# A change to a kernel

A Trainium2 kernel in raw Bass. Each change is traced through the code before it is run; then its result is given, and at the end why.

## The inputs

From the reference program:

~~~python
kernel_name = 'mk_rec_standalone_d1_rec_r8_55eb64'
_drawn_inputs = setup_inputs
def setup_inputs(seed: int=0):
    np.random.seed(seed)
    _w = jnp.asarray
    def _rec_inputs():
        import jax
        import jax.numpy as jnp
        _rk = jax.random.key(seed)
        r_x = -0.000849101 + 1.0004 * jax.random.normal(jax.random.fold_in(_rk, 1), (512, 39, 16), jnp.float32)
        return r_x
    r_x = _rec_inputs()
    def _L0_rec_setup():
        import jax, jax.numpy as jnp
        import numpy as np
        LAYER_SIZES = [128, 128, 128]
        F0 = 39
        D = 16
        B = 256
        key = jax.random.key(seed)
        ks = jax.random.split(key, 4)
        field_nums = [F0, LAYER_SIZES[0] // 2, LAYER_SIZES[1] // 2]
        x = jax.random.normal(ks[0], (B, F0, D), dtype=jnp.float32)
        W0 = jax.random.normal(ks[1], (F0 * field_nums[0], LAYER_SIZES[0]), dtype=jnp.float32) * 0.05
        W1 = jax.random.normal(ks[2], (F0 * field_nums[1], LAYER_SIZES[1]), dtype=jnp.float32) * 0.05
        W2 = jax.random.normal(ks[3], (F0 * field_nums[2], LAYER_SIZES[2]), dtype=jnp.float32) * 0.05
        b0 = jnp.zeros((LAYER_SIZES[0],), jnp.float32)
        b1 = jnp.zeros((LAYER_SIZES[1],), jnp.float32)
        b2 = jnp.zeros((LAYER_SIZES[2],), jnp.float32)
        return {'x': x, 'W0': W0, 'W1': W1, 'W2': W2, 'b0': b0, 'b1': b1, 'b2': b2}
    _L0_rec_all = _L0_rec_setup()
    _L0_rec_in = {k: v for k, v in _L0_rec_all.items() if k in ('W0', 'W1', 'W2', 'b0', 'b1', 'b2')}
    del _L0_rec_all
    return {'r_x': r_x, 'L0_rec_W0': _L0_rec_in['W0'], 'L0_rec_W1': _L0_rec_in['W1'], 'L0_rec_W2': _L0_rec_in['W2'], 'L0_rec_b0': _L0_rec_in['b0'], 'L0_rec_b1': _L0_rec_in['b1'], 'L0_rec_b2': _L0_rec_in['b2']}
def setup_inputs(seed=0):
    import zlib
    import numpy as np
    out = dict(_drawn_inputs(seed))
    spreads = {'L0_rec_b0': (0.0, 0.308), 'L0_rec_b1': (0.0, 0.481), 'L0_rec_b2': (0.0, 0.486)}
    factors = {}
    for name, (base, spread) in spreads.items():
        noise = np.random.default_rng([zlib.crc32(name.encode()), seed]).standard_normal(out[name].shape)
        drawn = base * np.exp(spread * noise) if base else spread * noise
        out[name] = jnp.asarray(drawn.astype(out[name].dtype))
    for name, factor in factors.items():
        out[name] = (out[name] * factor).astype(out[name].dtype)
    return out
~~~

## The kernel

This version passes the check below.

~~~python
from contextlib import ExitStack
import concourse.bass as bass
from concourse import mybir
F32 = mybir.dt.float32
F32R = mybir.dt.float32r
ALU = mybir.AluOpType
ACT = mybir.ActivationFunctionType
AX_X = mybir.AxisListType.X
FIELDS = 39
DIM = 16
BATCH = 512
SIZE = 128
HALF = SIZE // 2
COLS = BATCH * DIM
N = 512
BLOCKS = COLS // N
PAIRS = BLOCKS // 2
BB = N // DIM
SHIFTS = FIELDS // 2 + 1
PER = 3
T0 = -(-SHIFTS // PER)
P0 = PER * FIELDS
P0_LAST = (SHIFTS - PER * (T0 - 1)) * FIELDS
T12 = -(-FIELDS // 2)
G = 2
TILES = (T0, T12, T12)
KINDS = ("WPWP", "PWPWPPVPPV", "PPWPVPPWPV")
G12 = len(KINDS[1])
SCHEDULE = "111112100122221001212222"
SCHEDULE_1 = "112222222111000011111222"
WHOLE_RING, RAW_RING, HI_RING, LO_RING = 4, 4, 6, 4
V_LAG = 2
XREP_AT = 5
RELU0_AT = 21
RELU1_AT = 0
RELU2_AT = 3
SUM1_AT = 7
SUM2_AT = 8
assert KINDS[1][-1] == KINDS[2][-1] == "V"
def steps(schedule):
    seen, full = [0, 0, 0], []
    for c in schedule:
        layer = int(c)
        full.append((layer, seen[layer], KINDS[layer][seen[layer]]))
        seen[layer] += 1
    assert seen == [len(k) for k in KINDS]
    return full
STEP = steps(SCHEDULE)
STEP_1 = steps(SCHEDULE_1)
def order(j):
    if isinstance(j, int):
        return [e for e in (STEP_1 if j == 1 else STEP) if 0 <= j + (1, 0, -1)[e[0]] < BLOCKS]
    return STEP
def before(kinds, j, pos):
    here = sum(e[2] in kinds for e in order(j)[:pos])
    if isinstance(j, int):
        return here + sum(e[2] in kinds for i in range(-1, j) for e in order(i))
    return before(kinds, 1, 0) + (j - 1) * sum(e[2] in kinds for e in STEP) + here
def tiles_of(layer, g):
    return range(G * g, min(G * g + G, TILES[layer]))
def rows_of(layer, t):
    if layer == 0:
        return P0 if t < T0 - 1 else P0_LAST
    return 128
def weight_places():
    place, n = {}, {"split": 0, "whole": 0}
    for layer, g, kind in sorted(STEP):
        for t in tiles_of(layer, g):
            if kind != "W":
                place[layer, t] = n["split"]
                n["split"] += 1
            elif layer:
                place[layer, t] = n["whole"]
                n["whole"] += 1
            else:
                place[layer, t] = t
    return place, n["split"], n["whole"]
PLACE, N_SPLIT, N_WHOLE = weight_places()
SPLIT_TILES = [[t for l, g, k in sorted(STEP) if l == layer and k != "W" for t in tiles_of(l, g)]
               for layer in range(3)]
SPLIT_FROM = [PLACE[layer, ts[0]] for layer, ts in enumerate(SPLIT_TILES)]
SPLIT_COUNT = [len(ts) for ts in SPLIT_TILES]
SPLIT0 = [(PLACE[0, tiles_of(0, g)[0]], tiles_of(0, g)) for g, k in enumerate(KINDS[0]) if k != "W"]
SPLIT2_BEFORE = (1, 6)
ASIDE = 6
assert len(SPLIT0) > 0 and SPLIT_COUNT[1] <= 16 and SPLIT_COUNT[2] <= 16
def cin(nc, x, x0, w0a, w0b, w1, w2, w_rest, b, out):
    with ExitStack() as ctx:
        def sb(name, shape, dt=F32):
            return ctx.enter_context(nc.sbuf_tensor(name, shape, dt))
        def psum(name, shape):
            return ctx.enter_context(nc.psum_tensor(name, shape, F32))
        def sem(name):
            return ctx.enter_context(nc.semaphore(name))
        w0 = sb("w0", [P0, T0, SIZE])
        w_whole = sb("w_whole", [128, N_WHOLE, SIZE])
        w_hi = sb("w_hi", [128, N_SPLIT, SIZE], F32R)
        w_lo = sb("w_lo", [128, N_SPLIT, SIZE], F32R)
        bias = sb("bias", [128, 3])
        xfirst = sb("xfirst", [128, 1 + T0, N])
        xshift = xfirst[0:P0, 1:1 + T0, :]
        xwide = sb("xwide", [128, 2, T12, N])
        z_whole = sb("z_whole", [128, WHOLE_RING, G, N])
        z_raw = sb("z_raw", [128, RAW_RING, G, N])
        z_hi = sb("z_hi", [128, HI_RING, G, N], F32R)
        z_lo = sb("z_lo", [128, LO_RING, G, N], F32R)
        direct = sb("direct", [128, 2, N])
        last = sb("last", [128, N])
        sums01 = sb("sums01", [128, BATCH])
        sums2 = sb("sums2", [128, BATCH])
        acc = [psum(f"acc{l}", [128, N]) for l in range(3)]
        h = [psum("h0", [128, N]), psum("h1", [128, N])]
        xrep_psum = psum("xrep_psum", [128, N])
        z_psum = psum("z_psum", [128, G, N])
        stage = [None, xwide[:, 1, T12 - 4:T12, :].rearrange("p a (b s) -> p (a b) s", s=SIZE),
                 xwide[:, 1, T12 - 8:T12 - 4, :].rearrange("p a (b s) -> p (a b) s", s=SIZE)]
        w0t = direct[:].rearrange("p a (b s) -> p (a b) s", s=SIZE)[0:P0, 0:T0, :]
        w0_in = sem("w0_in")
        w0_folded = sem("w0_folded")
        w_staged = [None, sem("w1_staged"), sem("w2_staged")]
        w_whole_in = sem("w_whole_in")
        w_hi_made = sem("w_hi_made")
        w_lo_made = sem("w_lo_made")
        w1_lo_made = sem("w1_lo_made")
        bias_in = sem("bias_in")
        xfirst_in = sem("xfirst_in")
        xfirst_head_in = sem("xfirst_head_in")
        xw_in = [[sem(f"xw_in{p}_{g}") for g in range(G12)] for p in range(2)]
        made = {k: sem(f"z_made_{k}") for k in "WPV"}
        hi_made = sem("hi_made")
        lo_made = {"P": sem("lo_made_P"), "V": sem("lo_made_V")}
        whole_used = sem("whole_used")
        split_used = sem("split_used")
        xrep_ready = sem("xrep_ready")
        h_ready = [sem("h0_ready"), sem("h1_ready")]
        acc_read = [sem(f"acc_read{l}") for l in range(3)]
        summed = sem("summed")
        out_sent = sem("out_sent")
        def step_of(pair, par):
            return 2 * pair + 1 + par
        def slot(kinds, pair, par, pos, ring):
            j = step_of(pair, par)
            return before(kinds, j if isinstance(j, int) else 3 + par, pos) % ring
        for kinds, ring in (("W", WHOLE_RING), ("P", RAW_RING), ("PV", HI_RING), ("PV", LO_RING)):
            assert 2 * sum(e[2] in kinds for e in STEP) % ring == 0
        def place_of(j, layer):
            return [e[:2] for e in order(j)].index((layer, len(KINDS[layer]) - 1))
        def made_all(j, layer):
            kind = KINDS[layer][-1]
            return made[kind], before(kind, j, place_of(j, layer)) + 1
        def ready(eng, semaphore, value):
            if not isinstance(value, int) or value > 0:
                eng.wait_ge(semaphore, value)
        def take(eng, z, hi, lo, layer, g):
            n = len(tiles_of(layer, g))
            rows = P0 if layer == 0 else 128
            if layer and g == G12 - 1:
                under = slice(HALF, 128)
                eng.tensor_tensor(lo[:, 0:n - 1, :], z[:, 0:n - 1, :], hi[:, 0:n - 1, :].bitcast(F32), ALU.subtract)
                return eng.tensor_tensor(hi[under, n - 1, :], z[under, n - 1, :], hi[under, n - 1, :].bitcast(F32),
                                         ALU.subtract)
            return eng.tensor_tensor(lo[0:rows, 0:n, :], z[0:rows, 0:n, :], hi[0:rows, 0:n, :].bitcast(F32),
                                     ALU.subtract)
        block = ctx.enter_context(nc.Block())
        @block.sync
        def _(sp):
            def load_first(j, landed, slots=range(1 + T0)):
                src = bass.AP(x0.tensor, x0.offset + 128 * (1 + T0) * N * j + N * slots[0],
                              [[(1 + T0) * N, 128], [1, len(slots) * N]])
                sp.dma_start(xfirst[:, slots[0]:slots[-1] + 1, :], src).then_inc(landed, 16)
            def load_wide(j, half, g):
                src = bass.AP(x.tensor, x.offset + 128 * T12 * N * j + 128 * G * N * g, [[G * N, 128], [1, G * N]])
                sp.dma_start(xwide[:, half, G * g:G * (g + 1), :], src).then_inc(xw_in[half][g], 16)
            def refill(pair, par):
                j = step_of(pair, par)
                for pos, (layer, g, kind) in enumerate(order(j)):
                    if layer == 0 and g == len(KINDS[0]) - 1 and not (isinstance(j, int) and j + 2 >= BLOCKS):
                        sp.wait_ge(*made_all(j, 0))
                        load_first(j + 2, xfirst_in)
                    if layer == 2 and not (isinstance(j, int) and j + 1 >= BLOCKS):
                        sp.wait_ge(made[kind], before(kind, j, pos) + 1)
                        load_wide(j + 1, par, g)
            sp.dma_start(w0[:], w0a).then_inc(w0_in, 16)
            sp.dma_start(w0t, w0b).then_inc(w0_in, 16)
            load_first(0, xfirst_head_in, range(0, 1 + 2 * G))
            load_first(0, xfirst_in, range(1 + 2 * G, 1 + T0))
            sp.dma_start(bias[:], b).then_inc(bias_in, 16)
            sp.dma_start(stage[1][:, 0:SPLIT_COUNT[1], :], w1).then_inc(w_staged[1], 16)
            for g in range(ASIDE):
                load_wide(0, 0, g)
                if g == 0:
                    sp.dma_start(w_whole[:], w_rest).then_inc(w_whole_in, 16)
            sp.wait_ge(*made_all(-1, 0))
            load_first(1, xfirst_in)
            sp.dma_start(stage[2][:, 0:SPLIT_COUNT[2], :], w2).then_inc(w_staged[2], 16)
            for g in range(ASIDE, G12):
                load_wide(0, 0, g)
            for g in range(ASIDE):
                load_wide(1, 1, g)
            sp.wait_ge(*made_all(0, 0))
            load_first(2, xfirst_in)
            sp.wait_ge(w1_lo_made, 1)
            sp.wait_ge(w_lo_made, len(SPLIT0) + 1)
            for g in range(ASIDE, G12):
                load_wide(1, 1, g)
            for par in range(2):
                refill(0, par)
            with sp.Fori(1, PAIRS - 2) as pair:
                for par in range(2):
                    refill(pair, par)
            for par in range(2):
                refill(PAIRS - 2, par)
            done = BATCH - BB
            sp.wait_ge(summed, 2 * BLOCKS - 1)
            sp.dma_start(out[0:HALF, :], sums01[HALF:SIZE, :]).then_inc(out_sent, 16)
            sp.dma_start(out[HALF:SIZE, :], sums01[0:HALF, :]).then_inc(out_sent, 16)
            sp.dma_start(out[SIZE:2 * SIZE, 0:done], sums2[:, 0:done]).then_inc(out_sent, 16)
            sp.wait_ge(summed, 2 * BLOCKS)
            sp.dma_start(out[SIZE:2 * SIZE, done:BATCH], sums2[:, done:BATCH]).then_inc(out_sent, 16)
            sp.wait_ge(out_sent, 64)
        @block.vector
        def _(dve):
            def products(pair, par, pos):
                j = step_of(pair, par)
                layer, g, kind = order(j)[pos]
                n = len(tiles_of(layer, g))
                rows = P0 if layer == 0 else 128
                if layer == 0:
                    first = isinstance(j, int) and j == -1
                    if g == 0:
                        dve.wait_ge(xrep_ready, j + 2)
                    if first and g == 0:
                        dve.wait_ge(xfirst_head_in, 16)
                    elif g == (2 if first else 0):
                        dve.wait_ge(xfirst_in, 16 * (j + 2))
                    in0 = xrep_psum[0:P0, None, :].to_broadcast([P0, n, N])
                    in1 = xshift[:, G * g:G * g + n, :]
                elif layer == 1:
                    if g == 0:
                        dve.wait_ge(h_ready[0], 2 * (j + 1))
                    dve.wait_ge(xw_in[1 - par][g], 16 * (pair + par + 1))
                    in0 = h[0][:, None, :].to_broadcast([128, n, N])
                    in1 = xwide[:, 1 - par, G * g:G * g + n, :]
                else:
                    if g == 0:
                        dve.wait_ge(h_ready[1], 2 * j)
                    in0 = h[1][:, None, :].to_broadcast([128, n, N])
                    in1 = xwide[:, par, G * g:G * g + n, :]
                number = before(kind, j, pos)
                if kind == "W":
                    ready(dve, whole_used, number - WHOLE_RING + 1)
                    dst = z_whole[0:rows, slot("W", pair, par, pos, WHOLE_RING), 0:n, :]
                elif kind == "P":
                    ready(dve, lo_made["P"], number - RAW_RING + 1)
                    dst = z_raw[0:rows, slot("P", pair, par, pos, RAW_RING), 0:n, :]
                else:
                    ready(dve, lo_made["V"], number)
                    dst = z_psum[0:rows, 0:n, :]
                nc.vector.tensor_tensor(dst, in0, in1, ALU.mult).then_inc(made[kind], 1)
            def subtract(pair, par, pos):
                j = step_of(pair, par)
                layer, g, _ = order(j)[pos]
                number = before("PV", j, pos)
                dve.wait_ge(hi_made, number + 1)
                ready(dve, split_used, number - LO_RING + 1)
                take(nc.vector, z_psum,
                     z_hi[:, slot("PV", pair, par, pos, HI_RING)],
                     z_lo[:, slot("PV", pair, par, pos, LO_RING)], layer, g).then_inc(lo_made["V"], 1)
            def sum_direct(j, half):
                dve.wait_ge(acc_read[1], j + 1)
                nc.vector.tensor_reduce(sums01[:, bass.ds(BB * j, BB)],
                                        direct[:, half, :].rearrange("p (b d) -> p b d", d=DIM),
                                        AX_X, ALU.add).then_inc(summed, 1)
            def sum_last(j):
                dve.wait_ge(acc_read[2], j + 1)
                nc.vector.tensor_reduce(sums2[:, bass.ds(BB * j, BB)],
                                        last[:].rearrange("p (b d) -> p b d", d=DIM),
                                        AX_X, ALU.add).then_inc(summed, 1)
            def step(pair, par):
                j = step_of(pair, par)
                late = []
                if (not isinstance(j, int) or j > 0) and order(j - 1)[-1][2] == "V":
                    late.append((V_LAG - 1, pair + par - 1, 1 - par, len(order(j - 1)) - 1))
                for pos, (layer, g, kind) in enumerate(order(j)):
                    while late and (kind == "V" or pos > late[0][0]):
                        subtract(*late.pop(0)[1:])
                    if pos == SUM1_AT and not (isinstance(j, int) and j < 1):
                        sum_direct(j - 1, par)
                    if pos == SUM2_AT and not (isinstance(j, int) and j < 2):
                        sum_last(j - 2)
                    products(pair, par, pos)
                    if kind == "V":
                        late.append((pos + V_LAG, pair, par, pos))
                for p in late[:-1] if order(j)[-1][2] == "V" else late:
                    subtract(*p[1:])
            dve.wait_ge(w0_in, 32)
            nc.vector.tensor_tensor(w0[:], w0[:], w0t, ALU.add).then_inc(w0_folded, 1)
            for pos in range(len(order(-1))):
                products(-1, 0, pos)
            a, n = SPLIT_FROM[1], SPLIT_COUNT[1]
            dve.wait_ge(w_hi_made, len(SPLIT0) + 1)
            nc.vector.tensor_tensor(w_lo[:, a:a + n, :], stage[1][:, 0:n, :], w_hi[:, a:a + n, :].bitcast(F32),
                                    ALU.subtract).then_inc(w1_lo_made, 1)
            step(-1, 1)
            for par in range(2):
                step(0, par)
            with dve.Fori(1, PAIRS - 1) as pair:
                for par in range(2):
                    step(pair, par)
            for par in range(2):
                step(PAIRS - 1, par)
            subtract(PAIRS - 1, 1, len(order(BLOCKS)) - 1)
            sum_last(BLOCKS - 1)
        @block.gpsimd
        def _(pool):
            def subtract(pair, par, pos):
                j = step_of(pair, par)
                layer, g, _ = order(j)[pos]
                number = before("PV", j, pos)
                pool.wait_ge(hi_made, number + 1)
                ready(pool, split_used, number - LO_RING + 1)
                take(nc.gpsimd, z_raw[:, slot("P", pair, par, pos, RAW_RING)],
                     z_hi[:, slot("PV", pair, par, pos, HI_RING)],
                     z_lo[:, slot("PV", pair, par, pos, LO_RING)], layer, g).then_inc(lo_made["P"], 1)
            def step(pair, par):
                j = step_of(pair, par)
                for pos, (layer, g, kind) in enumerate(order(j)):
                    if (layer, g) == SPLIT2_BEFORE and isinstance(j, int) and j == 0:
                        split(stage[2][:, 0:SPLIT_COUNT[2], :], SPLIT_FROM[2], SPLIT_COUNT[2], 128, len(SPLIT0) + 2)
                    if kind == "P":
                        subtract(pair, par, pos)
            def split(raw, a, n, rows, hi_count):
                pool.wait_ge(w_hi_made, hi_count)
                nc.gpsimd.tensor_tensor(w_lo[0:rows, a:a + n, :], raw, w_hi[0:rows, a:a + n, :].bitcast(F32),
                                        ALU.subtract).then_inc(w_lo_made, 1)
            for i, (a, ts) in enumerate(SPLIT0):
                split(w0[:, ts[0]:ts[-1] + 1, :], a, len(ts), P0, i + 1)
            for par in range(2):
                step(-1, par)
            for par in range(2):
                step(0, par)
            with pool.Fori(1, PAIRS - 1) as pair:
                for par in range(2):
                    step(pair, par)
            for par in range(2):
                step(PAIRS - 1, par)
        @block.tensor
        def _(pe):
            def contract(pair, par, pos):
                j = step_of(pair, par)
                layer, g, kind = order(j)[pos]
                ts = tiles_of(layer, g)
                last_g = g == len(KINDS[layer]) - 1
                dst = acc[layer][:, :]
                number = before(kind, j, pos)
                def matmul(w, z, t, first, final):
                    rows = rows_of(layer, t)
                    return nc.tensor.matmul(dst, w[0:rows, PLACE[layer, t], :], z[0:rows, t - G * g, :],
                                            start=first and t == 0,
                                            stop=final and t == TILES[layer] - 1)
                if g == 0:
                    if layer == 2 and isinstance(j, int) and j == 1:
                        pe.wait_ge(w_lo_made, len(SPLIT0) + 1)
                    ready(pe, acc_read[layer], j + (1, 0, -1)[layer])
                if kind == "W":
                    pe.wait_ge(made["W"], number + 1)
                    z = z_whole[:, slot("W", pair, par, pos, WHOLE_RING)]
                    for t in ts:
                        mm = matmul(w0 if layer == 0 else w_whole, z, t, True, True)
                    mm.then_inc(whole_used, 1)
                    return
                if isinstance(j, int) and j == -1:
                    pe.wait_ge(w_lo_made, len(SPLIT0))
                pe.wait_ge(hi_made, before("PV", j, pos) + 1)
                hi = z_hi[:, slot("PV", pair, par, pos, HI_RING)]
                stacked = ts[-1] if layer and last_g else None
                ts = [t for t in ts if t != stacked]
                for t in ts:
                    matmul(w_hi, hi, t, True, False)
                for t in ts:
                    matmul(w_lo, hi, t, False, False)
                pe.wait_ge(lo_made[kind], number + 1)
                lo = z_lo[:, slot("PV", pair, par, pos, LO_RING)]
                for t in ts:
                    mm = matmul(w_hi, lo, t, False, stacked is None)
                if stacked is not None:
                    matmul(w_hi, hi, stacked, False, False)
                    mm = matmul(w_lo, hi, stacked, False, True)
                mm.then_inc(split_used, 1)
            def step(pair, par):
                for pos in range(len(order(step_of(pair, par)))):
                    contract(pair, par, pos)
            pe.wait_ge(w0_folded, 1)
            step(-1, 0)
            pe.wait_ge(w_whole_in, 16)
            pe.wait_ge(w1_lo_made, 1)
            step(-1, 1)
            for par in range(2):
                step(0, par)
            with pe.Fori(1, PAIRS - 1) as pair:
                for par in range(2):
                    step(pair, par)
            for par in range(2):
                step(PAIRS - 1, par)
        @block.scalar
        def _(act):
            def high_part(pair, par, pos):
                j = step_of(pair, par)
                layer, g, kind = order(j)[pos]
                n = len(tiles_of(layer, g))
                rows = P0 if layer == 0 else 128
                act.wait_ge(made[kind], before(kind, j, pos) + 1)
                ready(act, split_used, before("PV", j, pos) - HI_RING + 1)
                if kind == "P":
                    src = z_raw[0:rows, slot("P", pair, par, pos, RAW_RING), 0:n, :]
                else:
                    src = z_psum[0:rows, 0:n, :]
                nc.scalar.copy(z_hi[0:rows, slot("PV", pair, par, pos, HI_RING), 0:n, :], src).then_inc(hi_made, 1)
            def relu(dst, src, layer, rows):
                return nc.scalar.activation(dst, src, ACT.Relu, bias=bias[rows, layer:layer + 1])
            def wait_acc(layer, j):
                if KINDS[layer][-1] == "W":
                    act.wait_ge(whole_used, before("W", j, place_of(j, layer)) + 1)
                else:
                    act.wait_ge(split_used, before("PV", j, place_of(j, layer)) + 1)
            def copy_xrep(j):
                if isinstance(j, int) and j == -1:
                    act.wait_ge(xfirst_head_in, 16)
                else:
                    act.wait_ge(xfirst_in, 16 * (j + 2))
                if not isinstance(j, int) or j >= 0:
                    act.wait_ge(*made_all(j - 1, 0))
                nc.scalar.copy(xrep_psum[0:P0, :], xfirst[0:P0, 0, :]).then_inc(xrep_ready, 1)
            def relu0(j, half):
                wait_acc(0, j)
                if not isinstance(j, int) or j >= 0:
                    act.wait_ge(*made_all(j, 1))
                a = acc[0]
                relu(h[0][0:HALF, :], a[0:HALF, :], 0, slice(0, HALF)).then_inc(h_ready[0], 1)
                relu(h[0][HALF:, :], a[0:HALF, :], 0, slice(0, HALF)).then_inc(h_ready[0], 1)
                relu(direct[HALF:, half, :], a[HALF:, :], 0, slice(HALF, SIZE)).then_inc(acc_read[0], 1)
            def relu1(j, half):
                wait_acc(1, j - 1)
                if not isinstance(j, int) or j > 1:
                    act.wait_ge(*made_all(j - 1, 2))
                a = acc[1]
                relu(h[1][0:HALF, :], a[HALF:, :], 1, slice(HALF, SIZE)).then_inc(h_ready[1], 1)
                relu(h[1][HALF:, :], a[HALF:, :], 1, slice(HALF, SIZE)).then_inc(h_ready[1], 1)
                relu(direct[0:HALF, half, :], a[0:HALF, :], 1, slice(0, HALF)).then_inc(acc_read[1], 1)
            def relu2(j):
                wait_acc(2, j - 1)
                relu(last[:], acc[2][:, :], 2, slice(0, SIZE)).then_inc(acc_read[2], 1)
            def step(pair, par):
                j = step_of(pair, par)
                def has(low, high):
                    return not isinstance(j, int) or low <= j <= high
                for pos, (layer, g, kind) in enumerate(order(j)):
                    if (layer, g) == (0, 0) if isinstance(j, int) and j == 0 else \
                            pos == XREP_AT and has(0, BLOCKS - 2):
                        copy_xrep(j)
                    if pos == RELU0_AT and has(1, BLOCKS - 2):
                        relu0(j, par)
                    if pos == RELU1_AT and has(1, BLOCKS):
                        relu1(j, par)
                    if pos == RELU2_AT and has(2, BLOCKS):
                        relu2(j)
                    if isinstance(j, int) and j == 0 and (layer, g) == SPLIT2_BEFORE:
                        split_layer(2)
                    if kind != "W":
                        high_part(pair, par, pos)
                if isinstance(j, int) and j == 0:
                    relu0(j, par)
            def split(raw, a, n, rows):
                nc.scalar.copy(w_hi[0:rows, a:a + n, :], raw).then_inc(w_hi_made, 1)
            def split_layer(layer):
                act.wait_ge(w_staged[layer], 16)
                split(stage[layer][:, 0:SPLIT_COUNT[layer], :], SPLIT_FROM[layer], SPLIT_COUNT[layer], 128)
            copy_xrep(-1)
            act.wait_ge(w0_folded, 1)
            for a, ts in SPLIT0:
                split(w0[:, ts[0]:ts[-1] + 1, :], a, len(ts), P0)
            for pos, (_, _, kind) in enumerate(order(-1)):
                if kind != "W":
                    high_part(-1, 0, pos)
            split_layer(1)
            act.wait_ge(bias_in, 16)
            relu0(-1, 0)
            step(-1, 1)
            for par in range(2):
                step(0, par)
            with act.Fori(1, PAIRS - 1) as pair:
                for par in range(2):
                    step(pair, par)
            for par in range(2):
                step(PAIRS - 1, par)
            relu2(BLOCKS + 1)
def kernel(r_x, L0_rec_W0, L0_rec_W1, L0_rec_W2, L0_rec_b0, L0_rec_b1, L0_rec_b2):
    import numpy as np
    import concourse.bacc as bacc
    from concourse.bass_utils import run_bass_kernel_spmd
    x = np.asarray(r_x).transpose(1, 0, 2).reshape(FIELDS, BLOCKS, N).transpose(1, 0, 2)
    w0 = np.asarray(L0_rec_W0).reshape(FIELDS, FIELDS, SIZE)
    w0a = np.zeros((PER, FIELDS, T0, SIZE), np.float32)
    w0b = np.zeros((PER, FIELDS, T0, SIZE), np.float32)
    f = np.arange(FIELDS)
    for s in range(SHIFTS):
        g = (f + s) % FIELDS
        w0a[s // T0, :, s % T0] = w0[f, g]
        if s:
            w0b[s // T0, :, s % T0] = w0[g, f]
    pairs = [(t, T12 + t if t < T12 - 1 else t) for t in range(T12)]
    def tiled(w):
        w = w.reshape(FIELDS, HALF, SIZE)
        return w[pairs].reshape(T12, 128, SIZE).transpose(1, 0, 2)
    def some(w, layer, whole):
        return w[:, [t for g, k in enumerate(KINDS[layer]) if (k == "W") == whole for t in tiles_of(layer, g)]]
    def swapped(w):
        return np.concatenate([w[..., HALF:], w[..., :HALF]], axis=-1)
    w1 = tiled(swapped(np.asarray(L0_rec_W1)))
    w2 = tiled(np.asarray(L0_rec_W2))
    x0 = np.zeros((BLOCKS, 128, 1 + T0, N), np.float32)
    for a in range(PER):
        x0[:, FIELDS * a:FIELDS * (a + 1), 0] = x
        for t in range(T0):
            x0[:, FIELDS * a:FIELDS * (a + 1), 1 + t] = x[:, (f + T0 * a + t) % FIELDS]
    arrays = {
        "x": np.repeat(x[:, pairs].reshape(BLOCKS, G12, G, 2, N).transpose(0, 1, 3, 2, 4), HALF, axis=2),
        "x0": x0,
        "w0a": w0a.reshape(P0, T0, SIZE),
        "w0b": w0b.reshape(P0, T0, SIZE),
        "w1": some(w1, 1, False),
        "w2": some(w2, 2, False),
        "w_rest": np.concatenate([some(w1, 1, True), some(w2, 2, True)], axis=1),
        "b": np.stack([np.asarray(L0_rec_b0), swapped(np.asarray(L0_rec_b1)), np.asarray(L0_rec_b2)], axis=1),
    }
    arrays = {k: np.ascontiguousarray(v) for k, v in arrays.items()}
    nc = bacc.Bacc("TRN2", target_bir_lowering=False, num_devices=1,
                   dynamic_dma_scratch_size=1024)
    args = [nc.dram_tensor(k, v.shape, F32, kind="ExternalInput").ap() for k, v in arrays.items()]
    out = nc.dram_tensor("out", (2 * SIZE, BATCH), F32, kind="ExternalOutput").ap()
    cin(nc, *args, out)
    r = run_bass_kernel_spmd(nc, [arrays], core_ids=[0])
    return np.ascontiguousarray(r.results[0]["out"].T)
~~~

## The check

Each version is built for the chip and then run in the instruction-level simulator with its race detector on. The run must end, and the outputs must be finite and agree with the reference within bounds. A version can fail by a data race, a semaphore race, a deadlock, NaN or inf, wrong values, a read of memory that it has not written, or a refusal by the build. The simulator fills memory that was never written with NaN and refuses most reads of bytes that still belong to an earlier tile.

## Change 1, to the kernel above

~~~diff
--- before.py
+++ after.py
@@ -27,7 +27,8 @@
 KINDS = ("WPWP", "PWPWPPVPPV", "PPWPVPPWPV")
 G12 = len(KINDS[1])
 SCHEDULE = "111112100122221001212222"
-SCHEDULE_1 = "112222222111000011111222"
+SCHEDULE_0 = "111100001111112222222222"
+SCHEDULE_1 = "111222222211000011111222"
 WHOLE_RING, RAW_RING, HI_RING, LO_RING = 4, 4, 6, 4
 V_LAG = 2
 XREP_AT = 5
@@ -46,10 +47,10 @@
     assert seen == [len(k) for k in KINDS]
     return full
 STEP = steps(SCHEDULE)
-STEP_1 = steps(SCHEDULE_1)
+BEGIN = [steps(SCHEDULE_0), steps(SCHEDULE_1)]
 def order(j):
     if isinstance(j, int):
-        return [e for e in (STEP_1 if j == 1 else STEP) if 0 <= j + (1, 0, -1)[e[0]] < BLOCKS]
+        return [e for e in (BEGIN[j] if 0 <= j < len(BEGIN) else STEP) if 0 <= j + (1, 0, -1)[e[0]] < BLOCKS]
     return STEP
 def before(kinds, j, pos):
     here = sum(e[2] in kinds for e in order(j)[:pos])
@@ -82,7 +83,7 @@
 SPLIT_COUNT = [len(ts) for ts in SPLIT_TILES]
 SPLIT0 = [(PLACE[0, tiles_of(0, g)[0]], tiles_of(0, g)) for g, k in enumerate(KINDS[0]) if k != "W"]
 SPLIT2_BEFORE = (1, 6)
-ASIDE = 6
+WARM_START, WARM_H0 = 16, 8
 assert len(SPLIT0) > 0 and SPLIT_COUNT[1] <= 16 and SPLIT_COUNT[2] <= 16
 def cin(nc, x, x0, w0a, w0b, w1, w2, w_rest, b, out):
     with ExitStack() as ctx:
@@ -92,7 +93,7 @@
             return ctx.enter_context(nc.psum_tensor(name, shape, F32))
         def sem(name):
             return ctx.enter_context(nc.semaphore(name))
-        w0 = sb("w0", [P0, T0, SIZE])
+        w0 = sb("w0", [128, T0, SIZE])
         w_whole = sb("w_whole", [128, N_WHOLE, SIZE])
         w_hi = sb("w_hi", [128, N_SPLIT, SIZE], F32R)
         w_lo = sb("w_lo", [128, N_SPLIT, SIZE], F32R)
@@ -105,6 +106,7 @@
         z_hi = sb("z_hi", [128, HI_RING, G, N], F32R)
         z_lo = sb("z_lo", [128, LO_RING, G, N], F32R)
         direct = sb("direct", [128, 2, N])
+        zeros = sb("zeros", [128, N], F32R)
         last = sb("last", [128, N])
         sums01 = sb("sums01", [128, BATCH])
         sums2 = sb("sums2", [128, BATCH])
@@ -114,7 +116,7 @@
         z_psum = psum("z_psum", [128, G, N])
         stage = [None, xwide[:, 1, T12 - 4:T12, :].rearrange("p a (b s) -> p (a b) s", s=SIZE),
                  xwide[:, 1, T12 - 8:T12 - 4, :].rearrange("p a (b s) -> p (a b) s", s=SIZE)]
-        w0t = direct[:].rearrange("p a (b s) -> p (a b) s", s=SIZE)[0:P0, 0:T0, :]
+        w0t = direct[:].rearrange("p a (b s) -> p (a b) s", s=SIZE)[:, 0:T0, :]
         w0_in = sem("w0_in")
         w0_folded = sem("w0_folded")
         w_staged = [None, sem("w1_staged"), sem("w2_staged")]
@@ -122,6 +124,9 @@
         w_hi_made = sem("w_hi_made")
         w_lo_made = sem("w_lo_made")
         w1_lo_made = sem("w1_lo_made")
+        w2_lo_made = sem("w2_lo_made")
+        zero_set = sem("zero_set")
+        zeros_made = sem("zeros_made")
         bias_in = sem("bias_in")
         xfirst_in = sem("xfirst_in")
         xfirst_head_in = sem("xfirst_head_in")
@@ -180,28 +185,30 @@
                     if layer == 2 and not (isinstance(j, int) and j + 1 >= BLOCKS):
                         sp.wait_ge(made[kind], before(kind, j, pos) + 1)
                         load_wide(j + 1, par, g)
+            load_first(0, xfirst_head_in, range(0, 1 + G))
             sp.dma_start(w0[:], w0a).then_inc(w0_in, 16)
             sp.dma_start(w0t, w0b).then_inc(w0_in, 16)
-            load_first(0, xfirst_head_in, range(0, 1 + 2 * G))
-            load_first(0, xfirst_in, range(1 + 2 * G, 1 + T0))
+            load_first(0, xfirst_in, range(1 + G, 1 + T0))
+            sp.dma_start(stage[1][:, 0:SPLIT_COUNT[1], :], w1).then_inc(w_staged[1], 16)
+            load_wide(0, 0, 0)
+            sp.dma_start(w_whole[:], w_rest).then_inc(w_whole_in, 16)
             sp.dma_start(bias[:], b).then_inc(bias_in, 16)
-            sp.dma_start(stage[1][:, 0:SPLIT_COUNT[1], :], w1).then_inc(w_staged[1], 16)
-            for g in range(ASIDE):
+            for g in range(1, 4):
                 load_wide(0, 0, g)
-                if g == 0:
-                    sp.dma_start(w_whole[:], w_rest).then_inc(w_whole_in, 16)
             sp.wait_ge(*made_all(-1, 0))
             load_first(1, xfirst_in)
+            for g in range(4, 6):
+                load_wide(0, 0, g)
             sp.dma_start(stage[2][:, 0:SPLIT_COUNT[2], :], w2).then_inc(w_staged[2], 16)
-            for g in range(ASIDE, G12):
+            for g in range(6, G12):
                 load_wide(0, 0, g)
-            for g in range(ASIDE):
+            for g in range(G12 - 4):
                 load_wide(1, 1, g)
             sp.wait_ge(*made_all(0, 0))
             load_first(2, xfirst_in)
             sp.wait_ge(w1_lo_made, 1)
-            sp.wait_ge(w_lo_made, len(SPLIT0) + 1)
-            for g in range(ASIDE, G12):
+            sp.wait_ge(w2_lo_made, 1)
+            for g in range(G12 - 4, G12):
                 load_wide(1, 1, g)
             for par in range(2):
                 refill(0, par)
@@ -231,7 +238,7 @@
                         dve.wait_ge(xrep_ready, j + 2)
                     if first and g == 0:
                         dve.wait_ge(xfirst_head_in, 16)
-                    elif g == (2 if first else 0):
+                    elif g == (1 if first else 0):
                         dve.wait_ge(xfirst_in, 16 * (j + 2))
                     in0 = xrep_psum[0:P0, None, :].to_broadcast([P0, n, N])
                     in1 = xshift[:, G * g:G * g + n, :]
@@ -279,7 +286,7 @@
             def step(pair, par):
                 j = step_of(pair, par)
                 late = []
-                if (not isinstance(j, int) or j > 0) and order(j - 1)[-1][2] == "V":
+                if (not isinstance(j, int) or j > 1) and order(j - 1)[-1][2] == "V":
                     late.append((V_LAG - 1, pair + par - 1, 1 - par, len(order(j - 1)) - 1))
                 for pos, (layer, g, kind) in enumerate(order(j)):
                     while late and (kind == "V" or pos > late[0][0]):
@@ -291,17 +298,25 @@
                     products(pair, par, pos)
                     if kind == "V":
                         late.append((pos + V_LAG, pair, par, pos))
-                for p in late[:-1] if order(j)[-1][2] == "V" else late:
+                kept = order(j)[-1][2] == "V" and not (isinstance(j, int) and j == 0)
+                for p in late[:-1] if kept else late:
                     subtract(*p[1:])
+            def split(layer):
+                a, n = SPLIT_FROM[layer], SPLIT_COUNT[layer]
+                dve.wait_ge(w_hi_made, len(SPLIT0) + layer)
+                return nc.vector.tensor_tensor(w_lo[:, a:a + n, :], stage[layer][:, 0:n, :],
+                                               w_hi[:, a:a + n, :].bitcast(F32), ALU.subtract)
+            zero = z_whole[:, WHOLE_RING - 1, 0, :]
+            nc.vector.memset(zero, 0.0).then_inc(zero_set, 1)
+            dve.wait_ge(zero_set, 1)
+            nc.vector.tensor_copy(zeros[:], zero).then_inc(zeros_made, 1)
             dve.wait_ge(w0_in, 32)
             nc.vector.tensor_tensor(w0[:], w0[:], w0t, ALU.add).then_inc(w0_folded, 1)
             for pos in range(len(order(-1))):
                 products(-1, 0, pos)
-            a, n = SPLIT_FROM[1], SPLIT_COUNT[1]
-            dve.wait_ge(w_hi_made, len(SPLIT0) + 1)
-            nc.vector.tensor_tensor(w_lo[:, a:a + n, :], stage[1][:, 0:n, :], w_hi[:, a:a + n, :].bitcast(F32),
-                                    ALU.subtract).then_inc(w1_lo_made, 1)
+            split(1).then_inc(w1_lo_made, 1)
             step(-1, 1)
+            split(2).then_inc(w2_lo_made, 1)
             for par in range(2):
                 step(0, par)
             with dve.Fori(1, PAIRS - 1) as pair:
@@ -325,8 +340,6 @@
             def step(pair, par):
                 j = step_of(pair, par)
                 for pos, (layer, g, kind) in enumerate(order(j)):
-                    if (layer, g) == SPLIT2_BEFORE and isinstance(j, int) and j == 0:
-                        split(stage[2][:, 0:SPLIT_COUNT[2], :], SPLIT_FROM[2], SPLIT_COUNT[2], 128, len(SPLIT0) + 2)
                     if kind == "P":
                         subtract(pair, par, pos)
             def split(raw, a, n, rows, hi_count):
@@ -334,7 +347,7 @@
                 nc.gpsimd.tensor_tensor(w_lo[0:rows, a:a + n, :], raw, w_hi[0:rows, a:a + n, :].bitcast(F32),
                                         ALU.subtract).then_inc(w_lo_made, 1)
             for i, (a, ts) in enumerate(SPLIT0):
-                split(w0[:, ts[0]:ts[-1] + 1, :], a, len(ts), P0, i + 1)
+                split(w0[0:P0, ts[0]:ts[-1] + 1, :], a, len(ts), P0, i + 1)
             for par in range(2):
                 step(-1, par)
             for par in range(2):
@@ -360,7 +373,7 @@
                                             stop=final and t == TILES[layer] - 1)
                 if g == 0:
                     if layer == 2 and isinstance(j, int) and j == 1:
-                        pe.wait_ge(w_lo_made, len(SPLIT0) + 1)
+                        pe.wait_ge(w2_lo_made, 1)
                     ready(pe, acc_read[layer], j + (1, 0, -1)[layer])
                 if kind == "W":
                     pe.wait_ge(made["W"], number + 1)
@@ -390,8 +403,14 @@
             def step(pair, par):
                 for pos in range(len(order(step_of(pair, par)))):
                     contract(pair, par, pos)
+            def keep_clock(n):
+                for _ in range(n):
+                    nc.tensor.matmul(acc[2][:, :], zeros[:, 0:SIZE], zeros[:], start=True, stop=True)
+            pe.wait_ge(zeros_made, 1)
+            keep_clock(WARM_START)
             pe.wait_ge(w0_folded, 1)
             step(-1, 0)
+            keep_clock(WARM_H0)
             pe.wait_ge(w_whole_in, 16)
             pe.wait_ge(w1_lo_made, 1)
             step(-1, 1)
@@ -478,7 +497,7 @@
             copy_xrep(-1)
             act.wait_ge(w0_folded, 1)
             for a, ts in SPLIT0:
-                split(w0[:, ts[0]:ts[-1] + 1, :], a, len(ts), P0)
+                split(w0[0:P0, ts[0]:ts[-1] + 1, :], a, len(ts), P0)
             for pos, (_, _, kind) in enumerate(order(-1)):
                 if kind != "W":
                     high_part(-1, 0, pos)
@@ -500,14 +519,15 @@
     from concourse.bass_utils import run_bass_kernel_spmd
     x = np.asarray(r_x).transpose(1, 0, 2).reshape(FIELDS, BLOCKS, N).transpose(1, 0, 2)
     w0 = np.asarray(L0_rec_W0).reshape(FIELDS, FIELDS, SIZE)
-    w0a = np.zeros((PER, FIELDS, T0, SIZE), np.float32)
-    w0b = np.zeros((PER, FIELDS, T0, SIZE), np.float32)
+    w0a = np.zeros((128, T0, SIZE), np.float32)
+    w0b = np.zeros((128, T0, SIZE), np.float32)
     f = np.arange(FIELDS)
     for s in range(SHIFTS):
         g = (f + s) % FIELDS
-        w0a[s // T0, :, s % T0] = w0[f, g]
+        rows = FIELDS * (s // T0) + f
+        w0a[rows, s % T0] = w0[f, g]
         if s:
-            w0b[s // T0, :, s % T0] = w0[g, f]
+            w0b[rows, s % T0] = w0[g, f]
     pairs = [(t, T12 + t if t < T12 - 1 else t) for t in range(T12)]
     def tiled(w):
         w = w.reshape(FIELDS, HALF, SIZE)
@@ -526,8 +546,8 @@
     arrays = {
         "x": np.repeat(x[:, pairs].reshape(BLOCKS, G12, G, 2, N).transpose(0, 1, 3, 2, 4), HALF, axis=2),
         "x0": x0,
-        "w0a": w0a.reshape(P0, T0, SIZE),
-        "w0b": w0b.reshape(P0, T0, SIZE),
+        "w0a": w0a,
+        "w0b": w0b,
         "w1": some(w1, 1, False),
         "w2": some(w2, 2, False),
         "w_rest": np.concatenate([some(w1, 1, True), some(w2, 2, True)], axis=1),
~~~

### Trace

1. The diff in order.
   - `SCHEDULE_0` is new for step 0, `SCHEDULE_1` is reordered, and `order` picks them through `BEGIN`.
   - `ASIDE` goes; `WARM_START, WARM_H0 = 16, 8` arrive.
   - `w0` and `w0t` grow from 117 to 128 partitions.
   - New buffer `zeros` [128, 512] F32R.
   - New semaphores `w2_lo_made`, `zero_set`, `zeros_made`.
   - SP loads are reordered, and the head load covers slots 0..2.
   - DVE waits `xfirst_in` at g 1. It no longer carries a subtract from step 0 to step 1, takes over the layer 2 low split, and writes `zeros`.
   - Pool loses that split; its layer 0 splits, and ACT's, slice `w0[0:P0]`.
   - PE waits `w2_lo_made` and adds `keep_clock` into `acc[2]`.
   - The host builds `w0a`, `w0b` with 128 rows.

2. Schedules. `SCHEDULE_0` has 4+6 ones, 4 zeros, 10 twos. `SCHEDULE_1` has 3+2+5 ones, 7+3 twos, 4 zeros. Both meet the assert in `steps`. For j=0 layer 2 drops out (block -1), leaving 14 entries: layer 1 g0-3 at 0-3, layer 0 at 4-7, layer 1 g4-9 at 8-13. j=-1 keeps WPWP, since `0 <= j` excludes it from `BEGIN`. Steps 0 and 1 hold the same number of each kind as earlier, so `before(kinds, 1, 0) + (j - 1) * ...` and the ring slots agree from j=3.

3. SBUF space, bytes per partition:
   - `w0` 3584.
   - `w_whole` 8 tiles, 4096.
   - `w_hi` and `w_lo`, 35 tiles each (3+16+16), 35840 together.
   - `bias` 12, or 32 if padded.
   - `xfirst` 16384; `xwide` 81920.
   - `z_whole` 16384, `z_raw` 16384, `z_hi` 24576, `z_lo` 16384.
   - `direct` 4096; `zeros`, `last`, `sums01`, `sums2` 2048 each.

   The total is 227872 with the padded bias. The Trainium skill's SBUF page gives 224 KiB = 229376 active; less `dynamic_dma_scratch_size=1024` this is 228352. It fits by 480 bytes. Any builder constants beyond that are not printed, so this stays a small risk. PSUM remains 3+2+1+2 = 8 banks.

4. Is `zeros` written before PE reads it? `memset(zero)` on `z_whole` slot 3 raises `zero_set`; DVE waits for it, copies into F32R `zeros`, and raises `zeros_made`; PE has `pe.wait_ge(zeros_made, 1)`. Both matmul operands are F32R like `w_hi`/`z_hi`, with 128 stationary and 512 moving columns: one bank. Slot 3 is next written by W number 3, layer 1 g3 of j=0. By then DVE has waited `h_ready[0] >= 2`, which rests on `relu0(-1)`, hence PE's layer 0, hence `zeros_made`. The copy's read is over.

5. Does `keep_clock` disturb `acc[2]`? Its 24 matmuls are all on PE before j=0. Layer 2 starts at j=1 with `start=first and t == 0`, and the PSUM page says matmuls land in issue order. The first reader is `relu2` at j=2, after `wait_acc(2, 1)`. The zeros never reach a result.

6. First loads. Head slots 0..2 are xrep plus tiles 0, 1, exactly g0. The rest, slots 3..7, raise `xfirst_in` to 16, and g1 waits 16 because `g == (1 if first else 0)`. `load_first(1)` goes out after `made_all(-1, 0)`, whose producer passed that wait and `xrep_ready`; so neither the increments nor slot 0 can be confused. Block 1 needs 32 at j=0.

7. `w0` over 128 rows: both DMAs cover all 128 partitions, since the host arrays are (128, 7, 128) and zero-filled. `rows = FIELDS * (s // T0) + f` matches the old `[a, f]` flattening. `direct` holds 8 units of 128 and 7 are used. `relu0(-1)` overwrites `direct[64:128, 0]` only after ACT's `act.wait_ge(w0_folded, 1)`, so the fold has finished reading the wider alias.

8. Staging. `stage[1]` is `xwide[:, 1]` tiles 16-19, `stage[2]` tiles 12-15. `load_wide(1, 1, g)` for g 0..5 reaches tiles 0-11 only. Groups 6..9 follow waits on `w1_lo_made` and `w2_lo_made`. Each is raised by a DVE split that first waits `w_hi_made` at 3 or 4, so ACT's copy and DVE's subtraction are both done. SPLIT0 has two entries, and ACT's order is two, layer 1, layer 2, so the numbers 3 and 4 fit.

9. Can `split(2)` stall? DVE runs it after j=0. ACT's `split_layer(2)` sits before (1,6), position 10, and needs the stage 2 DMA, which SP queues after only `made_all(-1, 0)`. No cycle. PE waits `w2_lo_made` at layer 2 g0 of j=1; the removed Pool split left `w_lo_made` with a maximum of 2, and the remaining waits ask for at most 2.

10. Late subtracts. In j=0 V sits at positions 10 and 13. The first is flushed before product 13 (`kind == "V"`), the second after the loop because `kept` is false. Step 1 does not queue it again: `j > 1`. j=1 ends in layer 2 V and keeps it; j=2 picks it up. Every V is subtracted once, so `lo_made["V"]` counts stay right.

11. Is a cycle possible in j=0? ACT at position 4 does `copy_xrep(0)`, needing `xfirst_in` 32 and step -1's products, both free of j=0. DVE position 4 waits `xrep_ready >= 2`. PE position 4 waits `acc_read[0] >= 1`, raised by `relu0(-1)`. ACT's final `relu0(0)` needs PE position 7 and DVE product 13. DVE's final subtract needs `hi_made` for that V, issued on ACT before `relu0(0)`. All go forward.

12. j=1: ACT's `relu1` at position 0 waits layer 1's last split, which step 0's final subtract feeds. DVE layer 2 g0 at position 3 needs `h_ready[1] >= 2`, already on ACT's path. `sum_direct(0)` at 7 needs `acc_read[1] >= 1` from the same relu. `copy_xrep(1)` at 5 precedes layer 0 at 12-15 and needs `load_first(2)`, queued after `made_all(0, 0)`. `relu0(1)` at 21 waits DVE's layer 1 product at 20, past the `direct` read at 7.

13. SP for j=1 refills half 0 only after each layer 2 product's `made` count; layer 1 of step 0 has read those tiles by then on the same DVE stream. Block 1 groups 6..9 are issued before those waits, so layer 1 late in j=1 gets its data. Middle loop steps and the last steps use the untouched `STEP`.

14. No ordering hole, miscounted semaphore or unwritten read was found. The riskiest new access is the layer 2 staging area now split on DVE, closed by `sp.wait_ge(w2_lo_made, 1)`. The remaining doubt is the 480-byte SBUF margin, where a refusal would come at build. The forecast is a pass.

Verdict before the run: it passes the check (chance of passing: 83 in 100).

### Result

The version passed the check. It also gave the right result on a Trainium2 chip.

## Why change 1 passed

A near version failed with a data race:

~~~text
RaceCondition: Single-core race (core 0)
READ(z_whole) without proper synchronization with prior op WRITE(z_whole) which is DVE instruction #1, but this READ is only synchronized with DVE instructions through #0.
Prior Instruction I-386 : DVE Memset out=[dt.float32@z_whole_set+3072:[[4096, 128], [1, 512]]] mode=Const constant=0 
Current Instruction I-387 : DVE TensorCopy out=[dt.float32r@zeros_set:[[512, 128], [1, 512]]] in=[dt.float32@z_whole_set+3072:[[4096, 128], [1, 512]]]  update:S[zeros_made]++1
~~~

From that version to this one:

~~~diff
--- before.py
+++ after.py
@@ -126,4 +126,5 @@
         w1_lo_made = sem("w1_lo_made")
         w2_lo_made = sem("w2_lo_made")
+        zero_set = sem("zero_set")
         zeros_made = sem("zeros_made")
         bias_in = sem("bias_in")
@@ -307,5 +308,6 @@
                                                w_hi[:, a:a + n, :].bitcast(F32), ALU.subtract)
             zero = z_whole[:, WHOLE_RING - 1, 0, :]
-            nc.vector.memset(zero, 0.0)
+            nc.vector.memset(zero, 0.0).then_inc(zero_set, 1)
+            dve.wait_ge(zero_set, 1)
             nc.vector.tensor_copy(zeros[:], zero).then_inc(zeros_made, 1)
             dve.wait_ge(w0_in, 32)
~~~

The added chain on the Vector engine is the easiest place to break. `nc.vector.memset(zero, 0.0)` writes `z_whole` slot 3 and `tensor_copy(zeros[:], zero)` reads it at once. The version holds by `.then_inc(zero_set, 1)` followed by `dve.wait_ge(zero_set, 1)`.

The near version has neither `zero_set` nor the wait. Its message names the pair: I-386, the Memset at `z_whole_set+3072`, and I-387, the TensorCopy that reads the same bytes, "only synchronized with DVE instructions through #0". Offset 3072 is slot 3 (3 × 2 × 512 elements).

The rule stands in the message and in the Trainium skill's VectorE page: queue order on the engine does not make a same-engine read-after-write safe.

Downstream, `pe.wait_ge(zeros_made, 1)` orders the warm-up matmuls after the copy. Their output in `acc[2]` is overwritten by the `start` matmul of layer 2 at j=1 before `relu2` reads it. So stale zeros would not obviously reach the output; the near version on a chip is not run.

The moved layer 2 split holds by `sp.wait_ge(w2_lo_made, 1)` and `pe.wait_ge(w2_lo_made, 1)`.

The trace in hindsight. The forecast was right. Step 4 decided the point that the near version got wrong: it followed "`memset(zero)` on `z_whole` slot 3 raises `zero_set`; DVE waits for it". Step 14 ranked the staging area as riskiest; that access closes as stated.

Recounted: 24 warm-up matmuls, W number 3 in slot 3, V at positions 10 and 13 of j=0, stage tiles 12-15 and 16-19, 227872 bytes.

Step 3 rested on a guess for the padding of `bias` and for any builder constants; the result settles that the build found room. The pass also settles the doubt over cycles in steps 9 and 11 for this build.

To carry over. When a change adds two Vector instructions where the second reads what the first wrote in SBUF, check for an increment on the first and a wait on the same engine before the second.
